# A change to a kernel

A Trainium2 kernel in raw Bass. Each change is traced through the code before it is run; then its result is given, and at the end why.

## The inputs

From the reference program:

~~~python
kernel_name = 'mk_macaron_d1_jaxref_r8_6c8691'
~~~

The reference program's inputs, by name, type and shape:

~~~text
L0_attn_x: float32 [2, 1024, 128]
L0_attn_Wq: float32 [128, 128]
L0_attn_Wk: float32 [128, 128]
L0_attn_Wv: float32 [128, 128]
L0_attn_Wo: float32 [128, 128]
L0_ffn_Wqkv: float32 [6, 128, 3072]
L0_ffn_q_scale: float32 [6, 64]
L0_ffn_k_scale: float32 [6, 64]
L0_ffn_Wo: float32 [6, 1024, 128]
L0_ffn_ln_g: float32 [6, 128]
L0_ffn_ln_b: float32 [6, 128]
L0_ffn_W1: float32 [6, 128, 682]
L0_ffn_b1: float32 [6, 682]
L0_ffn_W2: float32 [6, 341, 128]
L0_ffn_b2: float32 [6, 128]
~~~

## The kernel

This version passes the check below. Parts that the changes do not touch are left out, as marked.

~~~python
from contextlib import ExitStack
import numpy as np
import concourse.bass as bass
from concourse import mybir
FP32 = mybir.dt.float32
BF16 = mybir.dt.bfloat16
INT32 = mybir.dt.int32
ALU = mybir.AluOpType
ACT = mybir.ActivationFunctionType
AX_X = mybir.AxisListType.X
P = 128
BATCH, SEQ, DIM = 2, 1024, 128
DEPTH, HEADS, DHEAD = 6, 16, 64
WINDOW = 32
INNER = HEADS * DHEAD
FF = int(DIM * 4 * 2 / 3)
FFB = [P, P, FF - 2 * P]
TILES = BATCH * SEQ // P
PAIRS = TILES // 2
TPB = SEQ // P
PADDED = WINDOW + SEQ
KEYS = 64 + WINDOW
QUAD = 4 * KEYS
BODIES = DEPTH * PAIRS
MASKED = -1.0e30
# ... lines 26 to 37 stand in the diff
        return FIRST_TURN.index(name)
    if isinstance(n, int) and n == BODIES:
        return len(TURN) * BODIES - SKIPPED + REST.index(name)
    return n * len(TURN) + (TURN.index(name) - SKIPPED)
def bank_of(n, name):
    if isinstance(n, int):
        return 5 + job(n, name) % 3
    return 5 + (TURN.index(name) - SKIPPED) % 3
# ... lines 46 to 51 stand in the diff
def known(eng, value):
    return value if isinstance(value, int) else eng.snap(value)
def pair_column(n):
    p = n % PAIRS
    return p * (2 * P) + p // (PAIRS // 2) * WINDOW + WINDOW
# ... lines 57 to 65 left out
class Rsqrt:
    def __init__(self, eng, done, count, x, xc, y, a, b):
        self.eng, self.done, self.count = eng, done, count
        self.x, self.xc, self.y, self.a, self.b = x, xc, y, a, b
        self.k = 0
    def step(self):
        e, k = self.eng, self.k
        if k:
            e.wait_ge(self.done, self.count + k)
# ... lines 75 to 86 left out
    def rest(self):
        while self.k < STEPS:
            self.step()
def layernorm_to_columns(nc, base, xT, ident, psum, name):
    with ExitStack() as ctx:
        sb = lambda n, s: ctx.enter_context(nc.sbuf_tensor(f"{name}_{n}", s, FP32))
        sem = lambda n: ctx.enter_context(nc.semaphore(f"{name}_{n}"))
        centred, square = sb("centred", [P, TILES, DIM]), sb("square", [P, TILES, DIM])
        mean, var, varc = sb("mean", [P, TILES]), sb("var", [P, TILES]), sb("varc", [P, TILES])
        rstd, ta, tb = sb("rstd", [P, TILES]), sb("ta", [P, TILES]), sb("tb", [P, TILES])
        stats, newton, normed, turned, evacuated = (sem(x) for x in ("stats", "newton", "normed", "turned", "evacuated"))
        block = ctx.enter_context(nc.Block())
        @block.vector
        def _(dve):
            full = [P, TILES, DIM]
            dve.tensor_reduce(mean[:], base[:], AX_X, ALU.add).then_inc(stats, 1)
# ... lines 103 to 105 left out
            dve.tensor_tensor(centred[:], base[:], spread(mean[:], full), ALU.add).then_inc(stats, 1)
            dve.wait_ge(stats, 3)
            dve.tensor_tensor(square[:], centred[:], centred[:], ALU.mult).then_inc(stats, 1)
            dve.wait_ge(stats, 4)
            dve.tensor_reduce(var[:], square[:], AX_X, ALU.add).then_inc(stats, 1)
# ... lines 111 to 117 left out
        def _(pe):
# ... lines 119 to 124 left out
        def _(act):
# ... lines 126 to 129 left out
def add_half_of_columns(nc, base, xT, ident, psum, name):
    with ExitStack() as ctx:
        sem = lambda n: ctx.enter_context(nc.semaphore(f"{name}_{n}"))
        turned, added = sem("turned"), sem("added")
        block = ctx.enter_context(nc.Block())
        @block.tensor
        def _(pe):
# ... lines 137 to 142 left out
        def _(dve):
# ... lines 144 to 147 left out
def stack(nc, dram, const, xT, psum, name):
# ... lines 149 to 151 left out
    with ctx:
        def sb(n, shape, dt=FP32):
            return ctx.enter_context(nc.sbuf_tensor(f"{name}_{n}", shape, dt))
        def sem(n):
            return ctx.enter_context(nc.semaphore(f"{name}_{n}"))
        w_qkv = sb("w_qkv", [P, 3 * INNER])
# ... lines 158 to 196 left out
        proj_full, s_full, tr_full = sem("proj_full"), sem("s_full"), sem("tr_full")
        tr_evac, v_evac, squared, exp_done = sem("tr_evac"), sem("v_evac"), sem("squared"), sem("exp_done")
        zeroed = sem("zeroed")
        xs_done, max_done, s_sub, sum_done, rec_done = (sem(x) for x in ("xs_done", "max_done", "s_sub", "sum_done", "rec_done"))
        rotary_done, norm2_done, newton = sem("rotary_done"), sem("norm2_done"), sem("newton")
        kprev_done, x1_done, xs2_done, ln_done, xn_done = (sem(x) for x in ("kprev_done", "x1_done", "xs2_done", "ln_done", "xn_done"))
        hidden_done, x2_done, ln_newton = sem("hidden_done"), sem("x2_done"), sem("ln_newton")
        tables_done, probs_normed, qk_added, qk_normed = (sem(x) for x in ("tables_done", "probs_normed", "qk_added", "qk_normed"))
        loaded = {x: sem(x + "_loaded") for x in "qkv"}
        scales_loaded, wo_loaded, ffn_loaded, v_moved = (sem(x) for x in ("scales_loaded", "wo_loaded", "ffn_loaded", "v_moved"))
        block = ctx.enter_context(nc.Block())
        def s_bank(q):
# ... lines 209 to 220 stand in the diff
                    wait(sp, tr_full, known(sp, job(PAIRS * l, "A*WO") + 1))
                sp.dma_start(w_o[:], dram["Wo"][bass.ds(l, 1), :, :].rearrange("o (j p) n -> p (o j) n", p=P)).then_inc(wo_loaded, 16)
            def load_ffn(l):
                wait(sp, x2_done, known(sp, PAIRS * l))
                sp.dma_start(w_1[:], dram["W1"][bass.ds(l, 1), :, :].rearrange("o p n -> p (o n)")).then_inc(ffn_loaded, 16)
                sp.dma_start(w_2[:, 0:2, :], dram["W2"][bass.ds(l, 1), 0:2 * P, :].rearrange("o (j p) n -> p (o j) n", p=P)).then_inc(ffn_loaded, 16)
                sp.dma_start(w_2[0:FFB[2], 2, :], dram["W2"][bass.ds(l, 1), 2 * P:FF, :].rearrange("o p n -> p (o n)")).then_inc(ffn_loaded, 16)
                sp.dma_start(ffn_cols[:], dram["ffn_cols"][bass.ds(l, 1), :, :].rearrange("o p n -> p (o n)")).then_inc(ffn_loaded, 16)
            def move_v(n, s):
                wait(sp, v_evac, 2 * (2 * n + s) + 2)
                now, before = v_tok[:, s, :], v_tok[:, 1 - s, :]
                sp.dma_start(v_win[0:WINDOW, s, 0, :], before[P - WINDOW:P, :]).then_inc(v_moved, 16)
                sp.dma_start(v_win[WINDOW:KEYS, s, 0, :], now[0:64, :]).then_inc(v_moved, 16)
# ... lines 234 to 266 stand in the diff
                if c == 0:
                    wait(pe, norm2_done, 4 * i)
                elif c < 3:
                    wait(pe, v_evac, 2 * (i - 1) + c)
                else:
# ... lines 272 to 278 stand in the diff
                i = 2 * n + s
                wait(pe, s_sub, 4 * i + q - 1)
                if q == 0:
                    pe.wait_ge(tr_evac, job(n, "AB"[s] + "KT0") + 1)
                    wait(pe, kprev_done, i)
                if q == 2:
                    pe.wait_ge(tr_evac, job(n, "AB"[s] + "KT1") + 1)
# ... lines 286 to 294 left out
            def tenant(n, name):
                wait(pe, tr_evac, job(n, name) - 2)
                return psum[:, bank_of(n, name), :]
            def turn_qk(n, s, what, half):
                name = "AB"[s] + what + str(half)
                bank = tenant(n, name)
                c = CHUNKS.index(what[0].lower() + str(half))
                pe.wait_ge(qk_normed, 4 * (2 * n + s) + c + 1)
                for j in range(4):
# ... lines 304 to 317 stand in the diff
                    for b in range(2):
                        for h2 in range(2):
                            h = 8 * half + 2 * pr + h2
                            last = nc.tensor.matmul(
                                bank[64 * h2:64 * h2 + 64, pr * P + 64 * b:pr * P + 64 * b + 64],
# ... lines 323 to 325 left out
                last.then_inc(tr_full, 1)
            def times_wo(n):
                bank = tenant(n, "A*WO")
                pe.wait_ge(tr_evac, job(n, "A*OT1") + 1)
                pe.wait_ge(wo_loaded, (n - 1) // PAIRS * 16 + 16)
                for j in range(8):
# ... lines 332 to 338 stand in the diff
                last.then_inc(tr_full, 1)
            def ffn_columns(n):
                bank = tenant(n, "B*XN")
                pe.wait_ge(xn_done, n)
                for t in range(2):
                    last = nc.tensor.transpose(bank[:, t * P:(t + 1) * P], xn_tok[:, t, :], ident[:])
                last.then_inc(tr_full, 1)
            def ffn_up(n, j):
                bank = tenant(n, f"B*H{j}")
                if j == 0:
                    pe.wait_ge(tr_evac, job(n, "B*XN") + 1)
                    pe.wait_ge(ffn_loaded, (n - 1) // PAIRS * 64 + 64)
                m = FFB[j]
                nc.tensor.matmul(bank[0:m, 0:2 * P], w_1[:, j * P:j * P + m], xnT[:], start=True, stop=True, skip_group_check=True)
                nc.tensor.matmul(bank[0:m, 2 * P:4 * P], w_1[:, FF + j * P:FF + j * P + m], xnT[:],
                                 start=True, stop=True, skip_group_check=True).then_inc(tr_full, 1)
            def ffn_down(n):
                bank = tenant(n, "B*FO")
                pe.wait_ge(hidden_done, 3 * n)
                for j, m in enumerate(FFB):
                    last = nc.tensor.matmul(bank[:, 0:2 * P], w_2[0:m, j, :], hidden[0:m, j, :], start=(j == 0), stop=(j == 2))
# ... lines 360 to 418 stand in the diff
            times_wo(BODIES)
            ffn_tokens(BODIES)
            ffn_columns(BODIES)
            for j in range(3):
                ffn_up(BODIES, j)
            ffn_down(BODIES)
        @block.scalar
        def _(act):
            def evac(n, name):
                act.wait_ge(tr_full, job(n, name) + 1)
                return psum[:, bank_of(n, name), :]
            def evac_q(n, s, half):
                bank = evac(n, "AB"[s] + f"QT{half}")
                wait(act, s_full, 4 * (2 * n + s))
                nc.scalar.activation(qT[:, 4 * half:4 * half + 4, :], bank.rearrange("p (j t) -> p j t", j=4),
                                     ACT.Copy).then_inc(tr_evac, 1)
            def evac_k(n, s, half):
                bank = evac(n, "AB"[s] + f"KT{half}").rearrange("p (j t) -> p j t", j=4)
# ... lines 437 to 440 left out
                last.then_inc(tr_evac, 1)
            def evac_v(i, par, c):
                act.wait_ge(proj_full, 6 * i + 5 + c)
                wait(act, v_moved, 48 * i)
                nc.scalar.activation(v_tok[:, par, 512 * c:512 * c + 512], psum[:, 1 + c, :], ACT.Copy).then_inc(v_evac, 1)
            def square(i, c):
                act.wait_ge(proj_full, 6 * i + c + 1)
                wait(act, norm2_done, 4 * (i - 1) + c + 1)
                nc.scalar.activation(squares[:, c, :], psum[:, c % 3, :], ACT.Square).then_inc(squared, 1)
            def exps(n, s, q):
                i = 2 * n + s
                act.wait_ge(s_sub, 4 * i + q + 1)
# ... lines 453 to 459 stand in the diff
                nc.scalar.activation(oT[:, 4 * half:4 * half + 4, (1 - s) * P:(2 - s) * P], bank.rearrange("p (j t) -> p j t", j=4),
                                     ACT.Copy).then_inc(tr_evac, 1)
            def evac_wo(n):
                bank = evac(n, "A*WO")
# ... lines 464 to 470 stand in the diff
                act.wait_ge(ffn_loaded, (n - 1) // PAIRS * 64 + 64)
                nc.scalar.activation(xnT[:], bank[:, 0:2 * P], ACT.Identity, bias=ffn_cols[:, 1:2], scale=ffn_cols[:, 0:1]).then_inc(tr_evac, 1)
            def evac_up(n, j):
                m = FFB[j]
                bank = evac(n, f"B*H{j}")
                wait(act, hidden_done, 3 * (n - 1))
                nc.scalar.activation(gate[0:m, j, :], bank[0:m, 2 * P:4 * P], ACT.Gelu, bias=ffn_cols[0:m, 5 + j:6 + j])
                nc.scalar.activation(up[0:m, j, :], bank[0:m, 0:2 * P], ACT.Identity, bias=ffn_cols[0:m, 2 + j:3 + j]).then_inc(tr_evac, 1)
            def evac_down(n):
                bank = evac(n, "B*FO")
                wait(act, x2_done, n - 1)
# ... lines 482 to 541 stand in the diff
            evac_wo(BODIES)
            evac_ffn_tokens(BODIES)
            evac_ffn_columns(BODIES)
            for j in range(3):
                evac_up(BODIES, j)
            evac_down(BODIES)
        @block.vector
        def _(dve):
            def shift(n, s):
                c = pair_column(n) + s * P
                dve.tensor_scalar(xs[0:64, s, :], xT[0:64, bass.ds(c, P)], 1.0, None, ALU.mult)
                dve.tensor_scalar(xs[64:P, s, :], xT[64:P, bass.ds(c - 1, P)], 1.0, None, ALU.mult).then_inc(xs_done, 1)
            def top_of(n, s, q):
                dve.wait_ge(s_full, 4 * (2 * n + s) + q + 1)
                dve.tensor_reduce(top[:, 4 * q:4 * q + 4], heads4(s_bank(q)), AX_X, ALU.max).then_inc(max_done, 1)
            def subtract_top(n, s, q):
                i = 2 * n + s
                dve.wait_ge(max_done, 4 * i + q + 1)
# ... lines 560 to 571 stand in the diff
            def rotate(i, par, c):
                bank = psum[:, c % 3, :].rearrange("p (h d) -> p h d", d=DHEAD)
                t = turn_tables[:, par, :].rearrange("p (f d) -> p f d", f=4)
                cos, sin = t[:, 2 * (c % 2), :], t[:, 2 * (c % 2) + 1, :]
                dve.wait_ge(squared, 4 * i + c + 1)
                if c == 0:
                    dve.wait_ge(tables_done, i + 1)
                wait(dve, qk_normed, 4 * (i - 1) + c + 1)
# ... lines 580 to 583 left out
                for lo, hi in ((0, hd), (hd, 0)):
                    x = dve.tensor_tensor(crossed_c[:, :, lo:lo + hd], bank[:, :, hi:hi + hd],
                                          sin[:, lo:lo + hd].unsqueeze(1).broadcast_to([P, 8, hd]), ALU.mult)
                x.then_inc(rotary_done, 1)
                wait(dve, newton, STEPS * i)
                dve.tensor_reduce(norm2[:, 8 * c:8 * c + 8], squares[:, c, :].rearrange("p (h d) -> p h d", d=DHEAD),
# ... lines 590 to 596 stand in the diff
                keep = 1.0 if s == 0 else inside[:, bass.ds((n + 1) % (TPB // 2), 1)]
                dve.tensor_scalar(kT[:, 1 - s, :, :, 0:WINDOW].rearrange("p j h t -> p (j h) t"),
                                  kT[:, s, :, :, P:P + WINDOW].rearrange("p j h t -> p (j h) t"), keep, None, ALU.mult).then_inc(kprev_done, 1)
            def attention_residual(n):
                c = pair_column(n - 1)
                dve.wait_ge(tr_evac, job(n, "A*WO") + 1)
                dve.tensor_tensor(x1T[:, bass.ds(c, 2 * P)], y1[:], xT[:, bass.ds(c, 2 * P)], ALU.add).then_inc(x1_done, 1)
                dve.wait_ge(x1_done, n)
                dve.tensor_scalar(xs2[0:64, :], x1T[0:64, bass.ds(c, 2 * P)], 1.0, None, ALU.mult)
                dve.tensor_scalar(xs2[64:P, :], x1T[64:P, bass.ds(c - 1, 2 * P)], 1.0, None, ALU.mult).then_inc(xs2_done, 1)
# ... lines 607 to 613 stand in the diff
                if step == 1:
                    x = dve.tensor_scalar(lmean[:], lmean[:], -1.0 / DIM, None, ALU.mult)
                if step == 2:
                    x = dve.tensor_tensor(xc_tok[:], x_tok[:], spread(lmean[:], full), ALU.add)
                if step == 3:
# ... lines 619 to 630 left out
            def gated(n, j):
                m = FFB[j]
                dve.wait_ge(tr_evac, job(n, f"B*H{j}") + 1)
                dve.tensor_tensor(hidden[0:m, j, :], up[0:m, j, :], gate[0:m, j, :], ALU.mult).then_inc(hidden_done, 1)
            def ffn_residual(n):
                c = pair_column(n - 1)
                dve.wait_ge(tr_evac, job(n, "B*FO") + 1)
                dve.tensor_tensor(xT[:, bass.ds(c, 2 * P)], y2[:], x1T[:, bass.ds(c, 2 * P)], ALU.add).then_inc(x2_done, 1)
            def turn(n):
# ... lines 640 to 738 stand in the diff
            dve.memset(norm2[:], 1.0).then_inc(zeroed, 1)
# ... lines 740 to 750 stand in the diff
            layernorm_rsqrt(BODIES).rest()
            layernorm_apply(BODIES)
            for j in range(3):
                gated(BODIES, j)
            ffn_residual(BODIES)
        @block.gpsimd
        def _(pool):
            def fold(i, n, s):
                pool.wait_ge(scales_loaded, i // TILES * 16 + 16)
# ... lines 760 to 805 stand in the diff
    BLOCKS = 2 * TILES
    ctx = ExitStack()
    with ctx:
        def sb(n, shape, dt=FP32):
# ... lines 810 to 828 left out
        loaded, kv_full, kv_evac, q_spread = sem("loaded"), sem("kv_full"), sem("kv_evac"), sem("q_spread")
        s_full, max_done, s_sub, exp_done = sem("s_full"), sem("max_done"), sem("s_sub"), sem("exp_done")
        sum_done, rec_done, probs_normed = sem("sum_done"), sem("rec_done"), sem("probs_normed")
# ... lines 832 to 839 left out
        def _(sp):
            sp.dma_start(w[:], dram["Wattn"].rearrange("f p n -> p f n")).then_inc(loaded, 16)
            sp.dma_start(head_rows[:], dram["head_rows"]).then_inc(loaded, 16)
        @block.tensor
        def _(pe):
            pe.wait_ge(loaded, 32)
# ... lines 846 to 859 left out
            def scores(t, s, q):
                wait(pe, s_sub, 4 * t + q - 1)
                pe.wait_ge(q_spread, t + 1)
                mask = masks[:, bass.ds(t // 2 % (TPB // 2) * QUAD, QUAD)] if s == 0 else masks[:, QUAD:2 * QUAD]
                nc.tensor.matmul(s_bank(q), ident16[:], mask, start=True, stop=False, skip_group_check=True)
                for h in range(4):
                    for b in range(2):
                        last = nc.tensor.matmul(s_bank(q)[64 * b:64 * b + 64, h * KEYS:(h + 1) * KEYS],
                                                q_heads[:, s, 4 * q + h, 64 * b:64 * b + 64],
                                                k_tile[:, s, 64 * b:64 * b + KEYS], start=False, stop=True, skip_group_check=True)
                last.then_inc(s_full, 1)
            def turn_probs(t, q):
                wait(pe, p_evac, 4 * t + q - 1)
                pe.wait_ge(probs_normed, 4 * t + q + 1)
                for h in range(4):
                    last = nc.tensor.transpose(psum[0:KEYS, 2 + q % 2, h * P:(h + 1) * P], probs_n[:, q, h * KEYS:(h + 1) * KEYS], ident[:])
                last.then_inc(p_turned, 1)
# ... lines 877 to 905 left out
        def _(act):
# ... lines 907 to 916 left out
            def exps(t, q):
                act.wait_ge(s_sub, 4 * t + q + 1)
                wait(act, probs_normed, 4 * (t - 1) + q + 1)
                nc.scalar.activation(probs[:, q, :], shifted[:, q, :], ACT.Exp).then_inc(exp_done, 1)
            def evac_p(t, q):
                act.wait_ge(p_turned, 4 * t + q + 1)
                nc.scalar.activation(pT[:, q, :], psum[0:KEYS, 2 + q % 2, :], ACT.Copy).then_inc(p_evac, 1)
# ... lines 924 to 940 left out
        def _(dve):
# ... lines 942 to 971 left out
        def _(pool):
# ... lines 973 to 980 left out
            def normalise(t, q):
                pool.wait_ge(rec_done, 4 * t + q + 1)
                wait(pool, p_turned, 4 * (t - 1) + q + 1)
                pool.tensor_tensor(heads4(probs_n[:, q, :]), heads4(probs[:, q, :]),
                                   spread(rtotal[:, 4 * q:4 * q + 4], [P, 4, KEYS]), ALU.mult).then_inc(probs_normed, 1)
# ... lines 986 to 999 left out
def macaron(nc, dram, out):
    ctx = ExitStack()
    with ctx:
# ... lines 1003 to 1011 left out
        psum = ctx.enter_context(nc.psum_tensor("psum", [P, 8, 512], FP32))
        with ExitStack() as load:
# ... lines 1014 to 1017 left out
            def _(sp):
# ... lines 1019 to 1023 left out
            def _(dve):
# ... lines 1025 to 1034 left out
        with ExitStack() as store:
# ... lines 1036 to 1038 left out
            def _(sp):
                sp.dma_start(out.rearrange("t p d -> p t d"), base[:]).then_inc(stored, 16)
                sp.wait_ge(stored, 16)
def rotary_constants():
    f = np.float32
    half = np.arange(0, DHEAD, 2, dtype=f)
# ... lines 1045 to 1050 left out
    scale = (base_scale[None, :].astype(f) ** power[:, None].astype(f)).astype(f)
    scale = np.concatenate([scale, scale], -1)
# ... lines 1053 to 1064 left out
def kernel(L0_attn_x, L0_attn_Wq, L0_attn_Wk, L0_attn_Wv, L0_attn_Wo, L0_ffn_Wqkv, L0_ffn_q_scale,
# ... lines 1066 to 1077 left out
    for part in range(2):
# ... lines 1079 to 1092 left out
    dram = {n: nc.dram_tensor(f"in_{n}", v.shape, mybir.dt.from_np(v.dtype), kind="ExternalInput").ap() for n, v in arrays.items()}
# ... lines 1094 to 1097 left out
~~~

## The check

Each version is built for the chip and then run in the instruction-level simulator with its race detector on. The run must end, and the outputs must be finite and agree with the reference within bounds. A version can fail by a data race, a semaphore race, a deadlock, NaN or inf, wrong values, a read of memory that it has not written, or a refusal by the build. The simulator fills memory that was never written with NaN and refuses most reads of bytes that still belong to an earlier tile.

## Change 1, to the kernel above

~~~diff
--- before.py
+++ after.py
@@ -26,12 +26,11 @@
 RSQRT_MAGIC = float(0x5F3759DF)
 STEPS = 11
 CHUNKS = ["q0", "k0", "q1", "k1", "v0", "v1"]
-TURN_A = ["QT0", "KT0", "QT1", "KT1", "*PT0", "*PT1", "*PT2", "*OT0", "*PT3", "*OT1", "*WO"]
-TURN_B = ["QT0", "KT0", "QT1", "KT1", "*XT", "PT0", "PT1", "PT2", "OT0", "*XN", "PT3", "*H0", "*H1", "*H2",
-          "OT1", "*FO"]
+TURN_A = ["*PT2", "*OT0", "*PT3", "*OT1", "*WO", "QT0", "KT0", "QT1", "KT1", "*XT", "PT0", "PT1"]
+TURN_B = ["PT2", "OT0", "PT3", "*XN", "OT1", "*H0", "*H1", "*H2", "QT0", "KT0", "QT1", "KT1", "*FO", "PT0", "PT1"]
 TURN = ["A" + x for x in TURN_A] + ["B" + x for x in TURN_B]
 FIRST_TURN = [x for x in TURN if "*" not in x]
-REST = ["A*PT0", "A*PT1", "A*PT2", "A*OT0", "A*PT3", "A*OT1", "A*WO", "B*XT", "B*XN", "B*H0", "B*H1", "B*H2", "B*FO"]
+REST = [x for x in TURN if "*" in x]
 SKIPPED = len(TURN) - len(FIRST_TURN)
 def job(n, name):
     if isinstance(n, int) and n == 0:
@@ -46,6 +45,8 @@
 assert len(TURN) % 3 == 0
 def of_tile_before(s, name):
     return "B" + name if s else "A*" + name
+def end_of_part_before(n, s, name):
+    return job(n, "A" + name) if s else (n - 1) * len(TURN) + (TURN.index("B" + name) - SKIPPED)
 def wait(eng, sem, value):
     if not (isinstance(value, int) and value <= 0):
         eng.wait_ge(sem, value)
@@ -209,12 +210,13 @@
             return psum[:, 3 + q % 2, 0:QUAD]
         @block.sync
         def _(sp):
-            def load_qkv(l):
-                for part, chunks_done in enumerate((3, 4, 6)):
-                    at = slice(part * INNER, (part + 1) * INNER)
-                    wait(sp, proj_full, known(sp, 6 * TILES * l - 6 + chunks_done) if not isinstance(l, int) or l else 0)
-                    sp.dma_start(w_qkv[:, at], dram["Wqkv"][bass.ds(l, 1), :, at].rearrange("o p n -> p (o n)")).then_inc(loaded["qkv"[part]], 16)
-                wait(sp, tables_done, TILES * l)
+            def load_columns(l, part):
+                at = slice(part * INNER, (part + 1) * INNER)
+                if not (isinstance(l, int) and l == 0):
+                    sp.wait_ge(proj_full, known(sp, 6 * TILES * l - 6 + (3, 4, 6)[part]))
+                sp.dma_start(w_qkv[:, at], dram["Wqkv"][bass.ds(l, 1), :, at].rearrange("o p n -> p (o n)")).then_inc(loaded["qkv"[part]], 16)
+            def load_scales(l):
+                wait(sp, tables_done, known(sp, TILES * l))
                 sp.dma_start(qk_scales[:], dram["qk_scales"][bass.ds(l, 1), :, :].rearrange("o p n -> p (o n)")).then_inc(scales_loaded, 16)
             def load_wo(l):
                 if not (isinstance(l, int) and l == 0):
@@ -234,33 +236,37 @@
                 sp.dma_start(v_win[:, s, 1, :], now[WINDOW:P, :]).then_inc(v_moved, 16)
             def layer(l, first, last):
                 n = PAIRS * l
+                move_v(n, 0)
+                if not first:
+                    load_wo(l)
                 move_v(n, 1)
                 if not first:
-                    load_wo(l)
-                move_v(n + 1, 0)
-                if not first:
                     load_ffn(l)
-                move_v(n + 1, 1)
-                move_v(n + 2, 0)
-                with sp.Fori(2, PAIRS - 1) as p:
+                with sp.Fori(1, PAIRS - 1) as p:
+                    move_v(n + p, 0)
                     move_v(n + p, 1)
-                    move_v(n + p + 1, 0)
+                move_v(n + PAIRS - 1, 0)
+                if not last:
+                    load_scales(l + 1)
+                    load_columns(l + 1, 0)
+                    load_columns(l + 1, 1)
                 move_v(n + PAIRS - 1, 1)
                 if not last:
-                    load_qkv(l + 1)
-                    move_v(n + PAIRS, 0)
-            load_qkv(0)
+                    load_columns(l + 1, 2)
+            load_columns(0, 0)
+            load_columns(0, 1)
+            load_scales(0)
+            load_columns(0, 2)
             load_wo(0)
             load_ffn(0)
             sp.wait_ge(zeroed, 2)
-            move_v(0, 0)
             layer(0, True, False)
             with sp.Fori(1, DEPTH - 1) as l:
                 layer(l, False, False)
             layer(DEPTH - 1, False, True)
         @block.tensor
         def _(pe):
-            def project(i, c):
+            def project(i, par, c):
                 if c == 0:
                     pe.wait_ge(xs_done, i + 1)
                 at = {"v": 2 * INNER, "q": 0, "k": INNER}[CHUNKS[c][0]] + 512 * int(CHUNKS[c][1])
@@ -272,7 +278,6 @@
                     wait(pe, norm2_done, 4 * i + c - 2)
                 if CHUNKS[c][1] == "0":
                     pe.wait_ge(loaded[CHUNKS[c][0]], i // TILES * 16 + 16)
-                par = 0 if isinstance(i, int) and i == 0 else project.parity
                 nc.tensor.matmul(psum[:, c % 3, :], xs[:, par, :], w_qkv[:, at:at + 512],
                                  start=True, stop=True).then_inc(proj_full, 1)
             def scores(n, s, q):
@@ -304,14 +309,18 @@
                     last = nc.tensor.transpose(bank[:, j * P:(j + 1) * P], qk[:, c, j * P:(j + 1) * P], ident[:])
                 last.then_inc(tr_full, 1)
             def turn_probs(n, s, q):
-                bank = tenant(n, of_tile_before(s, f"PT{q}"))
-                pe.wait_ge(probs_normed, 4 * (2 * n + s - 1) + q + 1)
+                name, i = ("AB"[s] + f"PT{q}", 2 * n + s) if q < 2 else (of_tile_before(s, f"PT{q}"), 2 * n + s - 1)
+                bank = tenant(n, name)
+                pe.wait_ge(probs_normed, 4 * i + q + 1)
                 for h in range(4):
                     last = nc.tensor.transpose(bank[0:KEYS, h * P:(h + 1) * P], probs_n[:, q, h * KEYS:(h + 1) * KEYS], ident[:])
                 last.then_inc(tr_full, 1)
             def times_v(n, s, half):
                 bank = tenant(n, of_tile_before(s, f"OT{half}"))
-                pe.wait_ge(tr_evac, job(n, of_tile_before(s, f"PT{2 * half + 1}")) + 1)
+                if half == 0:
+                    pe.wait_ge(tr_evac, end_of_part_before(n, s, "PT1") + 1)
+                else:
+                    pe.wait_ge(tr_evac, job(n, of_tile_before(s, "PT3")) + 1)
                 if half == 0:
                     pe.wait_ge(v_moved, 48 * (2 * n + s))
                 for pr in range(4):
@@ -332,7 +341,7 @@
                     last = nc.tensor.matmul(bank[:, 0:2 * P], w_o[:, j, :], oT[:, j, :], start=(j == 0), stop=(j == 7))
                 last.then_inc(tr_full, 1)
             def ffn_tokens(n):
-                bank = tenant(n, "B*XT")
+                bank = tenant(n, "A*XT")
                 pe.wait_ge(xs2_done, n)
                 for t in range(2):
                     last = nc.tensor.transpose(bank[:, t * P:(t + 1) * P], xs2[:, t * P:(t + 1) * P], ident[:])
@@ -360,59 +369,48 @@
                 last.then_inc(tr_full, 1)
             def turn(n):
                 first = isinstance(n, int) and n == 0
-                last = isinstance(n, int) and n == BODIES - 1
                 for s in range(2):
-                    more = not (last and s == 1)
+                    i = 2 * n + s
                     before = not (first and s == 0)
                     ffn = not first and s == 1
-                    i1 = 2 * n + s + 1
-                    project.parity = 1 - s
-                    for half in range(2):
-                        turn_qk(n, s, "QT", half)
-                        turn_qk(n, s, "KT", half)
-                    if more:
-                        project(i1, 0)
-                    scores(n, s, 0)
-                    if ffn:
-                        ffn_tokens(n)
-                    if more:
-                        project(i1, 1)
-                    scores(n, s, 1)
-                    if before:
-                        turn_probs(n, s, 0)
-                        turn_probs(n, s, 1)
-                    if more:
-                        project(i1, 2)
-                    scores(n, s, 2)
+                    wo = not first and s == 0
+                    project(i, s, 0)
+                    project(i, s, 1)
                     if before:
                         turn_probs(n, s, 2)
-                    if more:
-                        project(i1, 3)
-                    scores(n, s, 3)
+                    project(i, s, 2)
                     if before:
                         times_v(n, s, 0)
+                    project(i, s, 3)
+                    if before:
+                        turn_probs(n, s, 3)
+                    project(i, s, 4)
                     if ffn:
                         ffn_columns(n)
                     if before:
-                        turn_probs(n, s, 3)
-                    if more:
-                        project(i1, 4)
+                        times_v(n, s, 1)
+                    project(i, s, 5)
+                    if wo:
+                        times_wo(n)
                     if ffn:
                         for j in range(3):
                             ffn_up(n, j)
-                    if before:
-                        times_v(n, s, 1)
-                    if more:
-                        project(i1, 5)
+                    turn_qk(n, s, "QT", 0)
+                    turn_qk(n, s, "KT", 0)
+                    turn_qk(n, s, "QT", 1)
+                    scores(n, s, 0)
+                    turn_qk(n, s, "KT", 1)
+                    scores(n, s, 1)
+                    if wo:
+                        ffn_tokens(n)
                     if ffn:
                         ffn_down(n)
-                    if s == 0 and not first:
-                        times_wo(n)
-            for c in range(6):
-                project(0, c)
+                    scores(n, s, 2)
+                    turn_probs(n, s, 0)
+                    scores(n, s, 3)
+                    turn_probs(n, s, 1)
             over_turns(pe, turn)
-            for q in (0, 1, 2):
-                turn_probs(BODIES, 0, q)
+            turn_probs(BODIES, 0, 2)
             times_v(BODIES, 0, 0)
             turn_probs(BODIES, 0, 3)
             times_v(BODIES, 0, 1)
@@ -453,7 +451,7 @@
                 wait(act, probs_normed, 4 * (i - 1) + q + 1)
                 nc.scalar.activation(probs[:, q, :], shifted[:, q, :], ACT.Exp, scale=8.0).then_inc(exp_done, 1)
             def evac_p(n, s, q):
-                bank = evac(n, of_tile_before(s, f"PT{q}"))
+                bank = evac(n, "AB"[s] + f"PT{q}" if q < 2 else of_tile_before(s, f"PT{q}"))
                 nc.scalar.activation(pT[:, q, :], bank[0:KEYS, :], ACT.Copy).then_inc(tr_evac, 1)
             def evac_o(n, s, half):
                 bank = evac(n, of_tile_before(s, f"OT{half}"))
@@ -464,7 +462,7 @@
                 wait(act, x1_done, n - 1)
                 nc.scalar.activation(y1[:], bank[:, 0:2 * P], ACT.Copy).then_inc(tr_evac, 1)
             def evac_ffn_tokens(n):
-                bank = evac(n, "B*XT")
+                bank = evac(n, "A*XT")
                 nc.scalar.activation(x_tok[:], bank[:, 0:2 * P].rearrange("p (t d) -> p t d", t=2), ACT.Copy).then_inc(tr_evac, 1)
             def evac_ffn_columns(n):
                 bank = evac(n, "B*XN")
@@ -482,60 +480,47 @@
                 nc.scalar.activation(y2[:], bank[:, 0:2 * P], ACT.Identity, bias=ffn_cols[:, 8:9]).then_inc(tr_evac, 1)
             def turn(n):
                 first = isinstance(n, int) and n == 0
-                last = isinstance(n, int) and n == BODIES - 1
                 for s in range(2):
-                    more = not (last and s == 1)
+                    i = 2 * n + s
                     before = not (first and s == 0)
                     ffn = not first and s == 1
-                    i1 = 2 * n + s + 1
+                    wo = not first and s == 0
+                    square(i, 0)
+                    square(i, 1)
+                    if before:
+                        evac_p(n, s, 2)
+                    square(i, 2)
+                    if before:
+                        evac_o(n, s, 0)
+                    square(i, 3)
+                    if before:
+                        evac_p(n, s, 3)
+                    evac_v(i, s, 0)
+                    if ffn:
+                        evac_ffn_columns(n)
+                    if before:
+                        evac_o(n, s, 1)
+                    evac_v(i, s, 1)
+                    if wo:
+                        evac_wo(n)
+                    if ffn:
+                        for j in range(3):
+                            evac_up(n, j)
                     for half in range(2):
                         evac_q(n, s, half)
                         evac_k(n, s, half)
-                    if more:
-                        square(i1, 0)
-                    if ffn:
+                    exps(n, s, 0)
+                    if wo:
                         evac_ffn_tokens(n)
-                    exps(n, s, 0)
-                    if more:
-                        square(i1, 1)
-                    if before:
-                        evac_p(n, s, 0)
-                        evac_p(n, s, 1)
-                    exps(n, s, 1)
-                    if more:
-                        square(i1, 2)
-                    if before:
-                        evac_p(n, s, 2)
-                    exps(n, s, 2)
-                    if more:
-                        square(i1, 3)
-                    exps(n, s, 3)
-                    if before:
-                        evac_o(n, s, 0)
-                    if ffn:
-                        evac_ffn_columns(n)
-                    if before:
-                        evac_p(n, s, 3)
-                    if more:
-                        evac_v(i1, 1 - s, 0)
-                    if ffn:
-                        for j in range(3):
-                            evac_up(n, j)
-                    if before:
-                        evac_o(n, s, 1)
-                    if more:
-                        evac_v(i1, 1 - s, 1)
                     if ffn:
                         evac_down(n)
-                    if s == 0 and not first:
-                        evac_wo(n)
-            for c in range(4):
-                square(0, c)
-            evac_v(0, 0, 0)
-            evac_v(0, 0, 1)
+                    exps(n, s, 1)
+                    evac_p(n, s, 0)
+                    exps(n, s, 2)
+                    evac_p(n, s, 1)
+                    exps(n, s, 3)
             over_turns(act, turn)
-            for q in (0, 1, 2):
-                evac_p(BODIES, 0, q)
+            evac_p(BODIES, 0, 2)
             evac_o(BODIES, 0, 0)
             evac_p(BODIES, 0, 3)
             evac_o(BODIES, 0, 1)
@@ -560,12 +545,10 @@
                 wait(dve, exp_done, 4 * (i - 1) + q + 1)
                 dve.tensor_tensor(heads4(shifted[:, q, :]), heads4(s_bank(q)), spread(top[:, 4 * q:4 * q + 4], [P, 4, KEYS]),
                                   ALU.subtract).then_inc(s_sub, 1)
-            def sum_of(n, s, q):
-                i = 2 * n + s
+            def sum_of(i, q):
                 dve.wait_ge(exp_done, 4 * i + q + 1)
                 dve.tensor_reduce(total[:, 4 * q:4 * q + 4], heads4(probs[:, q, :]), AX_X, ALU.add).then_inc(sum_done, 1)
-            def invert_sum(n, s, q):
-                i = 2 * n + s
+            def invert_sum(i, q):
                 dve.wait_ge(sum_done, 4 * i + q + 1)
                 wait(dve, probs_normed, 4 * (i - 1) + q + 1)
                 dve.reciprocal(rtotal[:, 4 * q:4 * q + 4], total[:, 4 * q:4 * q + 4]).then_inc(rec_done, 1)
@@ -590,7 +573,6 @@
                                   AX_X, ALU.add).then_inc(norm2_done, 1)
             def norms(i):
                 dve.wait_ge(norm2_done, 4 * i + 4)
-                wait(dve, qk_normed, 4 * i)
                 return Rsqrt(dve, newton, STEPS * i, norm2[:], norm2c[:], rnorm[:], na[:], nb[:])
             def previous_keys(n, s):
                 dve.wait_ge(tr_evac, job(n, "AB"[s] + "KT1") + 1)
@@ -607,7 +589,7 @@
             def layernorm(n, step):
                 full = [P, 2, P]
                 if step == 0:
-                    dve.wait_ge(tr_evac, job(n, "B*XT") + 1)
+                    dve.wait_ge(tr_evac, job(n, "A*XT") + 1)
                     x = dve.tensor_reduce(lmean[:], x_tok[:], AX_X, ALU.add)
                 else:
                     dve.wait_ge(ln_done, 6 * (n - 1) + step)
@@ -640,99 +622,74 @@
                 first = isinstance(n, int) and n == 0
                 last = isinstance(n, int) and n == BODIES - 1
                 for s in range(2):
-                    more = not (last and s == 1)
+                    i = 2 * n + s
+                    before = not (first and s == 0)
                     ffn = not first and s == 1
-                    i1 = 2 * n + s + 1
-                    if ffn:
-                        attention_residual(n)
-                    top_of(n, s, 0)
-                    subtract_top(n, s, 0)
-                    if more:
-                        rotate(i1, 1 - s, 0)
-                    if ffn:
-                        layernorm(n, 0)
-                    top_of(n, s, 1)
-                    if ffn:
-                        layernorm(n, 1)
-                    subtract_top(n, s, 1)
-                    if ffn:
-                        layernorm(n, 2)
-                    if more:
-                        rotate(i1, 1 - s, 1)
-                    if ffn:
-                        layernorm(n, 3)
-                    sum_of(n, s, 0)
-                    if ffn:
-                        layernorm(n, 4)
-                    top_of(n, s, 2)
-                    if ffn:
-                        layernorm(n, 5)
-                    subtract_top(n, s, 2)
+                    wo = not first and s == 0
                     root = layernorm_rsqrt(n) if ffn else None
-                    invert_sum(n, s, 0)
-                    if ffn:
-                        root.step()
-                    if more:
-                        rotate(i1, 1 - s, 2)
-                    if ffn:
-                        root.step()
-                    top_of(n, s, 3)
-                    if ffn:
-                        root.step()
-                    subtract_top(n, s, 3)
-                    if ffn:
-                        root.step()
-                    sum_of(n, s, 1)
-                    if ffn:
-                        root.step()
-                    invert_sum(n, s, 1)
-                    if more:
-                        rotate(i1, 1 - s, 3)
-                    roots = norms(i1) if more else None
-                    if more:
+                    def root_steps(count):
+                        for _ in range(count if ffn else 0):
+                            root.step()
+                    rotate(i, s, 0)
+                    root_steps(2)
+                    if not (last and s == 1):
+                        shift(n + s, 1 - s)
+                    root_steps(1)
+                    if before:
+                        sum_of(i - 1, 2)
+                        root_steps(1)
+                        invert_sum(i - 1, 2)
+                    rotate(i, s, 1)
+                    root_steps(1)
+                    if before:
+                        sum_of(i - 1, 3)
+                        root_steps(1)
+                        invert_sum(i - 1, 3)
+                    root_steps(1)
+                    rotate(i, s, 2)
+                    root_steps(1)
+                    root_steps(1)
+                    rotate(i, s, 3)
+                    roots = norms(i)
+                    for _ in range(2):
                         roots.step()
-                    sum_of(n, s, 2)
-                    if more:
-                        roots.step()
-                    if ffn:
-                        root.step()
-                    invert_sum(n, s, 2)
-                    if more:
-                        roots.step()
-                    if ffn:
-                        root.step()
-                    sum_of(n, s, 3)
-                    if more:
-                        roots.step()
-                    if ffn:
-                        root.step()
-                    invert_sum(n, s, 3)
-                    if more:
-                        roots.step()
-                    if ffn:
-                        root.step()
-                    if more:
-                        previous_keys(n, s)
-                        roots.step()
-                    if ffn:
-                        root.step()
-                    if more:
-                        roots.step()
-                    if ffn:
-                        root.step()
-                    if more:
-                        roots.step()
+                        root_steps(1)
+                    roots.step()
                     if ffn:
                         layernorm_apply(n)
-                    if more:
-                        roots.step()
-                    if not last:
-                        shift(n + 1, s)
-                    if more:
-                        roots.rest()
+                    roots.rest()
+                    if wo:
+                        attention_residual(n)
                     if ffn:
                         for j in range(3):
                             gated(n, j)
+                    top_of(n, s, 0)
+                    subtract_top(n, s, 0)
+                    top_of(n, s, 1)
+                    if not (last and s == 1):
+                        previous_keys(n, s)
+                    subtract_top(n, s, 1)
+                    if wo:
+                        layernorm(n, 0)
+                    sum_of(i, 0)
+                    if wo:
+                        layernorm(n, 1)
+                    invert_sum(i, 0)
+                    top_of(n, s, 2)
+                    if wo:
+                        layernorm(n, 2)
+                    subtract_top(n, s, 2)
+                    if wo:
+                        layernorm(n, 3)
+                    sum_of(i, 1)
+                    if wo:
+                        layernorm(n, 4)
+                    invert_sum(i, 1)
+                    top_of(n, s, 3)
+                    if wo:
+                        layernorm(n, 5)
+                    subtract_top(n, s, 3)
+                    if ffn:
                         ffn_residual(n)
             dve.memset(kT[:], 0.0).then_inc(zeroed, 1)
             dve.memset(v_tok[:], 0.0).then_inc(zeroed, 1)
@@ -740,11 +697,11 @@
             dve.memset(x1T[:], 0.0).then_inc(zeroed, 1)
             dve.wait_ge(zeroed, 4)
             shift(0, 0)
-            shift(0, 1)
-            for c in range(4):
-                rotate(0, 0, c)
-            norms(0).rest()
             over_turns(dve, turn)
+            sum_of(2 * BODIES - 1, 2)
+            invert_sum(2 * BODIES - 1, 2)
+            sum_of(2 * BODIES - 1, 3)
+            invert_sum(2 * BODIES - 1, 3)
             attention_residual(BODIES)
             for step in range(6):
                 layernorm(BODIES, step)
@@ -760,46 +717,44 @@
                 wait(pool, norm2_done, 4 * (i - 1))
                 at = (n % (TPB // 2) * 2 + s) * (4 * DHEAD)
                 pool.tensor_tensor(turn_tables[:, s, :], tables[:, bass.ds(at, 4 * DHEAD)], qk_scales[:], ALU.mult).then_inc(tables_done, 1)
-            def normalise(n, s, q):
-                i = 2 * n + s
+            def normalise(i, q):
                 pool.wait_ge(rec_done, 4 * i + q + 1)
-                if not (isinstance(i, int) and i == 0):
-                    pool.wait_ge(tr_full, job(n, of_tile_before(s, f"PT{q}")) + 1)
                 pool.tensor_tensor(heads4(probs_n[:, q, :]), heads4(probs[:, q, :]),
                                    spread(rtotal[:, 4 * q:4 * q + 4], [P, 4, KEYS]), ALU.mult).then_inc(probs_normed, 1)
             def add(i, c):
                 pool.wait_ge(rotary_done, 4 * i + c + 1)
                 pool.tensor_tensor(straight[:, c, :], straight[:, c, :], crossed[:, c, :], ALU.add).then_inc(qk_added, 1)
-            def scale(i, c, turned):
+            def scale(i, c):
                 if c == 0:
                     pool.wait_ge(newton, STEPS * i + STEPS)
                     pool.wait_ge(qk_added, 4 * i + 4)
-                wait(pool, tr_full, turned)
                 pool.tensor_tensor(qk[:, c, :].rearrange("p (h d) -> p h d", d=DHEAD),
                                    straight[:, c, :].rearrange("p (h d) -> p h d", d=DHEAD),
                                    spread(rnorm[:, 8 * c:8 * c + 8], [P, 8, DHEAD]), ALU.mult).then_inc(qk_normed, 1)
             def turn(n):
+                first = isinstance(n, int) and n == 0
                 last = isinstance(n, int) and n == BODIES - 1
                 for s in range(2):
-                    more = not (last and s == 1)
-                    i1 = 2 * n + s + 1
-                    if more:
-                        fold(i1, n + s, 1 - s)
-                    for q in range(3):
-                        if more:
-                            add(i1, q)
-                        normalise(n, s, q)
-                    if more:
-                        add(i1, 3)
-                        for c in range(4):
-                            scale(i1, c, job(n, "AB"[s] + "KT1") + 1)
-                    normalise(n, s, 3)
+                    i = 2 * n + s
+                    before = not (first and s == 0)
+                    add(i, 0)
+                    if before:
+                        normalise(i - 1, 2)
+                    add(i, 1)
+                    if before:
+                        normalise(i - 1, 3)
+                    add(i, 2)
+                    add(i, 3)
+                    for c in range(4):
+                        scale(i, c)
+                    if not (last and s == 1):
+                        fold(i + 1, n + s, 1 - s)
+                    normalise(i, 0)
+                    normalise(i, 1)
             fold(0, 0, 0)
-            for c in range(4):
-                add(0, c)
-            for c in range(4):
-                scale(0, c, 0)
             over_turns(pool, turn)
+            normalise(2 * BODIES - 1, 2)
+            normalise(2 * BODIES - 1, 3)
 def window_attention(nc, dram, const, base, xT, psum):
     ident, ident16, masks = const["ident"], const["ident16"], const["masks"]
     HD = DIM // HEADS
~~~

### Trace

1. The hunks in order:
   - Job tables: `TURN_A` has 12 names, `TURN_B` 15, and `REST` is derived. This touches banks 5-7, `tr_full` and `tr_evac`.
   - `end_of_part_before` is new.
   - SP: `load_qkv` is split into `load_columns` and `load_scales`, and `move_v` is regrouped per tile. This touches `w_qkv`, `qk_scales`, `v_win`.
   - PE: `project` takes `par`. `turn_probs` takes PT0/PT1 from the tile's own part. `times_v` has a new wait. XT moves to part A. The turn is reordered.
   - ACT: `evac_p`, `evac_ffn_tokens` and the turn order.
   - DVE: `sum_of` and `invert_sum` take `i`. `norms` loses `qk_normed`. The turn is reordered and `shift` runs one tile ahead.
   - Pool: `normalise` and `scale` lose their `tr_full` waits. The turn is reordered and there is an epilogue.

2. Numbering. 12 + 15 = 27, so the assert on 3 holds. Starred names are 6 in A (PT2, OT0, PT3, OT1, WO, XT) and 5 in B (XN, H0-H2, FO), so `SKIPPED` = 11 and `FIRST_TURN` has 16 names. Turn 0 uses jobs 0-15; turn 1 starts at 27 - 11 = 16. For `BODIES` = 48 the rest start at 27*48 - 11 = 1285, and turn 47 ends at 27*47 + 26 - 11 = 1284. The count is unbroken. Is the symbolic bank the same? 27n vanishes mod 3, so yes.

3. Does issue order equal job order? PE with s=0, n≥1: PT2, OT0, PT3, OT1, WO, QT0, KT0, QT1, KT1, XT, PT0, PT1. With s=1: PT2, OT0, PT3, XN, OT1, H0-H2, QT0, KT0, QT1, KT1, FO, PT0, PT1. Both match the tables. ACT gives the same two sequences. Turn 0 drops the starred names on both, and the epilogue runs PT2, OT0, PT3, OT1, WO, XT, XN, H0-H2, FO, which is `REST`. The wait `tr_evac >= job(n, name) - 2` therefore means the bank's tenant three jobs ago was evacuated.

4. Is the new `times_v` wait right? At s=1 it is `job(n, "APT1") + 1`. At s=0 it is (n-1)*27 + 26 - 11 + 1. For n=1 that is 16, and `FIRST_TURN.index("BPT1")` is 15, so it agrees. For n=48 it is 1285, one past job 1284. Half 1 waits for PT3, which follows PT2. All four `pT` slices are ready when read. WAR on `pT[0]`: `evac_p(i,0)` follows `evac_o` of both halves of tile i-1 on ACT, each of which waited on `tr_full`.

5. Removed wait in `normalise`. Can Pool overwrite `probs_n[0]` under tile i-1's transpose? `rec_done` 4i+1 comes from `sum_of(i,0)`, from `exp_done` 4i+1, from `exps(i,0)`. ACT is FIFO, and `evac_p` PT0 of tile i-1 stands earlier with its `tr_full` wait. For q=2, `normalise(i-1,2)` follows `exps(i-1,2)`, behind PT2 of tile i-2. For q=1 and 3 the same chain holds: PT1(i-1) is evacuated before `exps(i-1,3)`, PT3(i-2) before `exps(i-1,0)`.

6. Removed wait in `scale`. `qk[c]` was read by tile i-1's `turn_qk`. `scale(i)` waits `newton` 11i+11, which needs `rotate(i,*)`, which needs `squared`, hence ACT `square(i,0)`, issued after all four QT/KT evacuations of tile i-1. Closed. Removed `wait(dve, qk_normed, 4 * i)` in `norms` guarded `rnorm`. `rotate(i,3)` still waits `qk_normed` 4(i-1)+4 = 4i just before on DVE.

7. Projection banks and `xs`. `project(i,·,0)` waits `norm2_done` 4i. c=1 and 2 wait `v_evac` 2i-1 and 2i; c=3 waits 4i+1. Each covers the earlier reader of banks 0-2. `shift(n+s, 1-s)` writes the slot read by `project(i-1)`. It follows `rotate(i,0)`, which implies `proj_full` 6i+1, and the Trainium skill states matmuls complete in program order. `xs_done` is 1 after `shift(0,0)`, 2 during tile 0, so tile i finds i+1. Contents: s=0 gives pair n half 1, s=1 gives pair n+1 half 0, the next tile. Its c-1 column belongs to pair n, rewritten only by `ffn_residual(n+1)`, a turn later.

8. Start of tile i as a wait cycle? PE: project 0, 1, PT2. PT2 needs `normalise(i-1,2)`, after `add(i,0)`, after `rotate(i,0)`, after `square(i,0)`: all need only project 0. Project 3 needs `rotate(i,0)`. PT3 needs `normalise(i-1,3)`, after `add(i,1)`, after `rotate(i,1)`, from `square(i,1)`, which precedes PT2's evacuation. Project 4 needs `rotate(i,1)`. XN needs `layernorm_apply(n)`, after `rotate(i,3)`, after `square(i,3)`; project 3 is issued earlier. Project 5 needs `rotate(i,2)`. No cycle.

9. End of tile i. `scores` 0 needs KT0; KT1 is transposed before `scores` 1, and q=1 still uses half 0. DVE: top 0, subtract 0, top 1, `previous_keys` (KT1 evacuated before `exps` 0), subtract 1. XT needs `xs2_done`, from `attention_residual`, which stands before top 0 and needs WO. WO follows project 5. PT0 needs `invert_sum(i,0)`, before top 2; ACT evacuates it between `exps` 1 and 2. PT1 needs `scores` 3 (subtract 1) and `invert_sum(i,1)`, which precedes top 3; `exps` 3 then follows. FO needs `gated`, before top 0. No cycle.

10. Rsqrt interleave. In a turn with `ffn`, the `root_steps` are 2+1+1+1+1+1+1+1+2 = 11 = `STEPS`, before `layernorm_apply(n)`. All six layernorm steps ran at s=0. The body of `layernorm_rsqrt` is left out. Sum counters advance (i-1,2), (i-1,3), (i,0), (i,1), contiguous, and DVE and Pool epilogues add q=2 and 3 for tile 95.

11. Keys and values. `previous_keys(i)` writes `kT[1-s]` last read by `scores(i-1)`; it follows top 1's `s_full` 4i+2. `evac_k(i)` follows `evac_q(i)`'s `s_full` 4i, behind `kprev_done` i-1, so the copy from tile i-2 has read its slot. Part of `evac_k` is left out. `move_v(i)` waits `v_evac` 2i+2, hence project 5 of tile i, after both `times_v` halves of tile i-1. `evac_v(i)` waits `v_moved` 48i, so no two tiles' increments mix.

12. SP at a layer end. `load_scales(1)` waits `tables_done` 16, reached by `fold(15)` in tile 14. Pool needs it at `fold(16)`, in tile 15. Columns wait `proj_full` 93, 94 and 96 for l=1, exactly the last uses. `move_v(7,1)` needs v of tile 15, independent of the q and k loads. `load_wo(1)` waits WO of turn 8 after `move_v(8,0)`; `load_ffn(1)` waits `x2_done` 8 after `move_v(8,1)`. Neither blocks a value needed sooner. Each layer moves 2 + 12 + 2 = 16 tiles.

13. `turn_tables[1-s]` is written by `fold(i+1)` after `norm2_done` 4i, so `rotate(i-1)` has finished. `oT`: OT0 at s=1 is evacuated behind `evac_wo(n)` on ACT, so WO's read is over. No new buffer or operand form appears.

14. No fault was found. The riskiest access is Pool's unguarded rewrite of `probs_n`, closed by `act.wait_ge(tr_full, job(n, name) + 1)` ahead of `exps` on ACT. The residue lies in left-out bodies. The forecast is a pass.

Verdict before the run: it passes the check (chance of passing: 88 in 100).

### Result

The version passed the check.

## Why change 1 passed

A near version failed with a data race:

~~~text
RaceCondition: Single-core race (core 0)
READ(f1_norm2) without proper synchronization with prior op WRITE(f1_norm2) which is DVE instruction #35, but this READ is only synchronized with DVE instructions through #29.
Prior Instruction I-1992 : DVE TensorReduce out=[dt.float32@f1_norm2_set+8:[[32, 128], [1, 8]]] in=[dt.float32@f1_squares_set+512:[[2048, 128], [64, 8], [1, 64]]] op=AluOpType.add axis=AxisListType.X  update:S[f1_norm2_done]++1
[cut]
~~~

From that version to this one:

~~~diff
--- before.py
+++ after.py
@@ -573,4 +573,5 @@
                                   AX_X, ALU.add).then_inc(norm2_done, 1)
             def norms(i):
+                dve.wait_ge(norm2_done, 4 * i + 4)
                 return Rsqrt(dve, newton, STEPS * i, norm2[:], norm2c[:], rnorm[:], na[:], nb[:])
             def previous_keys(n, s):
@@ -648,8 +649,7 @@
                     rotate(i, s, 2)
                     root_steps(1)
+                    root_steps(1)
+                    rotate(i, s, 3)
                     roots = norms(i)
-                    if ffn:
-                        root.step()
-                    rotate(i, s, 3)
                     for _ in range(2):
                         roots.step()
~~~

The easiest place to break was the read of `norm2` at the start of each tile's Newton steps. `rotate(i, s, c)` has the DVE reduce into `norm2[:, 8 * c:8 * c + 8]`, and `norms(i)` hands `norm2[:]` to `Rsqrt`. In `step`, the printed `e.wait_ge(self.done, self.count + k)` runs only under `if k:`, so the first step has no wait of its own there. The line that covers it is `dve.wait_ge(norm2_done, 4 * i + 4)`, the count that `rotate(i, s, 3)` completes.

The near version lacks that line. Its message names the c = 1 write (`f1_norm2_set+8`, from `f1_squares_set+512`), DVE #35, with the reader synchronised only through #29. The reading instruction is not named; likely it is the first `roots.step()`. The rule comes from the message, and the Trainium skill on VectorE agrees: the drain does not make a same-engine read-after-write safe.

Placement matters too. The near version built `norms(i)` before `rotate(i, s, 3)`; with the wait inside it there, the DVE would wait for its own later increment (not run). This version calls `rotate(i, s, 3)` first. The removed `wait(dve, qk_normed, 4 * i)` is repeated in that rotate as 4(i-1)+4.

On a chip. No chip run of this version is shown, and a pass in the simulator leaves that open.

The trace in hindsight. The forecast was right. One clause is too wide: step 7 says that the `c - 1` column belongs to pair n, but by `pair_column` it lies in columns that no pair writes where the next pair opens a batch (p = 0 and 4); its conclusion is unaffected. Steps 5 to 9 carried the pass by tracing each removed wait and the new order on the four compute engines; step 12 did the same for SP. Step 6 came closest to the decisive place, but treated only the dropped `qk_normed` wait; no step asked what orders the read of `norm2` after the four reductions, so the kept `norm2_done` wait went unexamined. Step 14 named `probs_n` as the riskiest access; its closing chain holds. Step 10 rested on the left-out body of `layernorm_rsqrt`, step 11 partly on that of `evac_k`; the result settles both for the simulator only.

To carry over. When a staged computation is reordered within one engine, check that its first step, which may carry no wait, is covered by a wait for the last producer's count, by another wait that implies that producer is complete, or by an explicit drain, and that this wait or drain is issued after that producer.
